# A change to a kernel

A Trainium2 kernel in raw Bass. Each change is traced through the code before it is run; then its result is given, and at the end why.

## The inputs

From the reference program:

~~~python
kernel_name = 'mk_xattn_seq_d1_seqx_r2_aae670'
_drawn_inputs = setup_inputs
def setup_inputs(seed: int=0):
    np.random.seed(seed)
    _w = jnp.asarray
    def _rec_inputs():
        import jax
        import jax.numpy as jnp
        _rk = jax.random.key(seed)
        x = -0.000125 + 0.9999 * jax.random.normal(jax.random.fold_in(_rk, 1), (8, 100, 1024), jnp.float32)
        _lenS = 100 - jax.random.randint(jax.random.fold_in(_rk, 7), (8,), 0, max(1, 100 // 4) + 1, jnp.int32)
        _lenS2 = 722 - jax.random.randint(jax.random.fold_in(_rk, 8), (8,), 0, max(1, 722 // 4) + 1, jnp.int32)
        _ctx_1024P = jax.random.normal(jax.random.fold_in(_rk, 11), (8, 16, 512), jnp.float32)
        _ctx_1024c = jax.random.dirichlet(jax.random.fold_in(_rk, 511), 0.3 * jnp.ones((16,), jnp.float32), (8, 722))
        _ctx_1024t = jnp.einsum('bsk,bkd->bsd', _ctx_1024c, _ctx_1024P)
        _ctx_1024t = _ctx_1024t * jax.lax.rsqrt(jnp.mean(jnp.square(_ctx_1024t)) + 1e-12) * 0.953939
        ctx_1024 = 4.13588e-05 + 0.999923 * (_ctx_1024t + 0.3 * jax.random.normal(jax.random.fold_in(_rk, 611), (8, 722, 512), jnp.float32))
        return (x, ctx_1024)
    x, ctx_1024 = _rec_inputs()
    def _L0_xattn_setup():
        import jax, jax.numpy as jnp
        import numpy as np
        EPS = 1e-06
        def _rmsnorm(x, w):
            var = jnp.mean(jnp.square(x), axis=-1, keepdims=True)
            return x * jax.lax.rsqrt(var + EPS) * w
        key = jax.random.key(seed)
        ks = jax.random.split(key, 6)
        B, N, M = (4, 2048, 1024)
        d_model, memory_dim = (1024, 512)
        hidden_states = jax.random.normal(ks[0], (B, N, d_model), dtype=jnp.float32)
        memory = jax.random.normal(ks[1], (B, M, memory_dim), dtype=jnp.float32)
        W_mem = jax.random.normal(ks[2], (d_model, memory_dim), dtype=jnp.float32) / np.sqrt(memory_dim)
        W_gate = jax.random.normal(ks[3], (d_model, 2 * d_model), dtype=jnp.float32) / np.sqrt(2 * d_model)
        b_gate = jax.random.normal(ks[4], (d_model,), dtype=jnp.float32) * 0.01
        norm_w = jnp.ones((d_model,), dtype=jnp.float32)
        return {'hidden_states': hidden_states, 'memory': memory, 'W_mem': W_mem, 'W_gate': W_gate, 'b_gate': b_gate, 'norm_w': norm_w}
    _L0_xattn_all = _L0_xattn_setup()
    _L0_xattn_in = {k: v for k, v in _L0_xattn_all.items() if k in ('W_mem', 'W_gate', 'b_gate', 'norm_w')}
    del _L0_xattn_all
    return {'x': x, 'ctx_1024': ctx_1024, 'L0_xattn_W_mem': _L0_xattn_in['W_mem'], 'L0_xattn_W_gate': _L0_xattn_in['W_gate'], 'L0_xattn_b_gate': _L0_xattn_in['b_gate'], 'L0_xattn_norm_w': _L0_xattn_in['norm_w']}
def setup_inputs(seed=0):
    import zlib
    import numpy as np
    out = dict(_drawn_inputs(seed))
    spreads = {'L0_xattn_norm_w': (1.0, 0.2)}
    factors = {'L0_xattn_b_gate': 50.344}
    for name, (base, spread) in spreads.items():
        noise = np.random.default_rng([zlib.crc32(name.encode()), seed]).standard_normal(out[name].shape)
        drawn = base * np.exp(spread * noise) if base else spread * noise
        out[name] = jnp.asarray(drawn.astype(out[name].dtype))
    for name, factor in factors.items():
        out[name] = (out[name] * factor).astype(out[name].dtype)
    return out
~~~

## The kernel

This version passes the check below. Parts that the changes do not touch are left out, as marked.

~~~python
from contextlib import ExitStack
import concourse.bass as bass
from concourse import mybir
B, N, D = 8, 100, 1024
M, C = 722, 512
P = 128
R = B * N
H = R // 2
KD, KC = D // P, C // P
MT = M // P
ML = M - MT * P
MH = M // 2
BANK = 512
WB = KD * P
EPS = 1e-6
WARM_UP = 34
FIRST, CHUNK = 416, 128
ROWS2, LATE = (R - FIRST) // CHUNK, R - CHUNK
FC = FIRST // 4
TURN = ((0, 1), (2, 3), (5, 4))
J_MEM = 0
J_GX = J_MEM + KD // 2
J_MC = J_GX + KD
J_G2 = J_MC + KD // 2
STEPS = [(0, 0, FIRST), (1, 0, FIRST), (0, FIRST, R)] + [(t, 0, FIRST) for t in range(2, KD)] \
    + [(t, FIRST, R) for t in range(1, KD - 1)] + [(KD - 1, FIRST, LATE), (KD - 1, LATE, R)]
LAST = len(STEPS) - 1
END0 = STEPS.index((KD - 1, 0, FIRST))
W_HOME = (2, 6, 0, 3, 4, 5, 1, 2)
SPLIT_AT = {n: n + 2 for n in range(KD - 2)}
def build(nc, xT, ctxT, ctxN, w_mem, w_gate_x, w_mem_t, w_gate_mc, b_gate, norm_w, outT, out_rows):
    F32, F32R = mybir.dt.float32, mybir.dt.float32r
    ALU, ACT, AX = mybir.AluOpType, mybir.ActivationFunctionType, mybir.AxisListType
    top = ExitStack()
    with top:
        def sb(scope, name, shape, dt=F32):
            return scope.enter_context(nc.sbuf_tensor(name, shape, dt))
        def sem(name):
            return top.enter_context(nc.semaphore(name))
# ... lines 40 to 43 left out
        acc = sb(top, "acc", [P, KD, R])
# ... lines 45 to 47 left out
        ident = sb(top, "ident", [P, P])
        bias_t = sb(top, "bias_t", [P, KD])
        norm_t = sb(top, "norm_t", [P, KD])
# ... lines 51 to 64 left out
            pt_hi = sb(attn, "pt_hi", [P, MT + 1, N], F32R)
            pt_lo = sb(attn, "pt_lo", [P, MT + 1, N], F32R)
            pc = sb(attn, "pc", [N, C])
        mc = sb(top, "mc", [P, KD, R])
        x_again = sb(top, "x_again", [P, KD, R])
        gate = sb(top, "gate", [P, 2, BANK])
        square = sb(top, "square", [P, 2, BANK])
        square_sum = sb(top, "square_sum", [P, R])
        mean_w = sb(top, "mean_w", [P, 1])
        ones = sb(top, "ones", [P, P])
        minus_half = sb(top, "minus_half", [P, 4])
        rms = sb(top, "rms", [FC, 4])
        rms_late = sb(top, "rms_late", [CHUNK, ROWS2])
        rms_diag = sb(top, "rms_diag", [FC, 4, FC])
        w_hi.append(sb(top, "w_hi2", [P, WB], F32R))
        w_lo.append(sb(top, "w_lo2", [P, WB], F32R))
        q_flat = [a.rearrange("p k r -> p (k r)") for a in (q_hi, q_lo)]
        for i in range(3):
            w_hi.append(q_flat[0][:, i * WB:(i + 1) * WB])
            w_lo.append(q_flat[1][:, i * WB:(i + 1) * WB])
        w_hi.append(sb(top, "w_hi3", [P, WB], F32R))
        w_lo.append(sb(top, "w_lo3", [P, WB], F32R))
        row_out = x_again.rearrange("p k r -> p (k r)")[0:CHUNK, 0:ROWS2 * D]
        ps = top.enter_context(nc.psum_tensor("ps", [P, 8 * BANK], F32))
        def bank(i, cols, rows=P, at=0):
            return ps[0:rows, i * BANK + at:i * BANK + at + cols]
        scores = ps[0:N, 0:2 * (BANK + 1)].rearrange("p (h m) -> p h m", h=2)[:, :, 0:MH]
        GXB, PTB, PTB5, PCB = 2, 4, 5, 6
        G2B, RIB = 4, 3
        def late_mean(i, n=1):
            return bank(6, n, CHUNK, 8 + i) if i < ROWS2 - 1 else bank(7, n, CHUNK, BANK - 1)
        def gate_bank(n):
            r0, r1 = STEPS[n][1:]
            return bank(G2B + n % 2, r1 - r0)
        x_in = [sem(f"x_in{k}") for k in range(KD)]
        x_second_in, second_hi_done, second_lo_done = sem("x_second_in"), sem("second_hi_done"), sem("second_lo_done")
        x_first_in, w_first_in = sem("x_first_in"), [sem(f"w_first_in{i}") for i in range(2)]
        w_in = [sem(f"w_in{s}") for s in range(2)]
        ct_in = [sem(f"ct_in{s}") for s in range(2)]
        cn_in = [sem(f"cn_in{s}") for s in range(2)]
        const_in = sem("const_in")
        xa_in = sem("xa_in")
        stored = sem("stored")
# ... lines 108 to 123 left out
        gate_made = sem("gate_made")
# ... lines 125 to 132 left out
        mc_saved = sem("mc_saved")
        gate_summed, seeded = sem("gate_summed"), sem("seeded")
        gate_done = sem("gate_done")
        gated, fused = sem("gated"), sem("fused")
        squared, weighted = sem("squared"), sem("weighted")
        summed = sem("summed")
        mean_copied = sem("mean_copied")
        rooted, late_rooted = sem("rooted"), sem("late_rooted")
        diag_done = sem("diag_done")
        inv_made = sem("inv_made")
        mean_w_set = sem("mean_w_set")
        late_mean_made = sem("late_mean_made")
        late_squared = sem("late_squared")
        turned = sem("turned")
        out_done = sem("out_done")
        row_left, row_right = sem("row_left"), sem("row_right")
        ct_rows = ctxT.rearrange("b c m -> (b c) m")
        cn_rows = ctxN.rearrange("b m c -> (b m) c")
        wgx_rows = w_gate_x.rearrange("t p n -> (t p) n")
        out_v = outT.rearrange("(k p) r -> p k r", p=P)
        block = top.enter_context(nc.Block())
        @block.sync
        def _(sp):
            def load_x(k):
                sp.dma_start(acc[:, k, :], xT[k * P:(k + 1) * P, :]).then_inc(x_in[k], 16)
            def load_w(j, src, slot):
                if not isinstance(j, int) or j >= 2:
                    sp.wait_ge(w_lo_done, j - 1)
                sp.dma_start(w_stage[:, slot, :], src).then_inc(w_in[slot], 16)
            def load_ctxT(b, first=False):
                for s in range(2):
                    if not first:
                        sp.wait_ge(ct_lo_done, 2 * b - 1 + s)
                    sp.dma_start(ct_stage[:, 2 * s:2 * s + 2, :],
                                 ct_rows[bass.ds(b * C + s * 2 * P, 2 * P), :]
                                 .rearrange("(k p) m -> p k m", p=P)).then_inc(ct_in[s], 16)
            def load_ctx(b, first=False):
                if not first:
                    sp.wait_ge(cn_lo_done, 2 * b - 1)
                sp.dma_start(cn_stage[:, 0:3, :], cn_rows[bass.ds(b * M, 3 * P), :]
                             .rearrange("(t p) c -> p t c", p=P)).then_inc(cn_in[0], 16)
                if not first:
                    sp.wait_ge(cn_lo_done, 2 * b)
                sp.dma_start(cn_stage[:, 3:MT, :], cn_rows[bass.ds(b * M + 3 * P, (MT - 3) * P), :]
                             .rearrange("(t p) c -> p t c", p=P)).then_inc(cn_in[1], 16)
                sp.dma_start(cn_stage[0:ML, MT, :],
                             cn_rows[bass.ds(b * M + MT * P, ML), :]).then_inc(cn_in[1], 16)
            sp.dma_start(acc[:, 0, 0:H], xT[0:P, 0:H]).then_inc(x_first_in, 16)
            for i in range(2):
                cols = slice(i * C // 2, (i + 1) * C // 2)
                sp.dma_start(w_stage[:, 0, cols], w_mem[0][:, cols]).then_inc(w_first_in[i], 16)
            sp.dma_start(acc[:, 0, H:R], xT[0:P, H:R]).then_inc(x_in[0], 16)
            sp.dma_start(w_stage[:, 0, C:WB], w_mem[0][:, C:WB]).then_inc(w_in[0], 16)
            sp.dma_start(acc[:, 1, 0:H], xT[P:2 * P, 0:H]).then_inc(x_second_in, 16)
            sp.dma_start(acc[:, 1, H:R], xT[P:2 * P, H:R]).then_inc(x_in[1], 16)
            load_x(2)
            load_w(1, w_mem[1], 1)
# ... lines 190 to 197 left out
            load_ctx(0, first=True)
            sp.dma_start(bias_t[:, :], b_gate).then_inc(const_in, 16)
            sp.dma_start(norm_t[:, :], norm_w).then_inc(const_in, 16)
            load_w(J_GX, w_gate_x[0], 0)
            load_w(J_GX + 1, w_gate_x[1], 1)
            def ahead(b, slot):
                load_w(J_GX + 2 + b, wgx_rows[bass.ds((b + 2) * P, P), :], slot)
                load_ctxT(b + 1)
                load_ctx(b + 1)
# ... lines 207 to 210 left out
            load_ctx(B - 1)
            load_w(J_MC + 1, w_mem_t[1], 1)
            load_w(J_MC + 2, w_mem_t[2], 0)
            load_w(J_MC + 3, w_mem_t[3], 1)
            load_w(J_G2, w_gate_mc[0], 0)
            sp.wait_ge(mc_made, 1)
            sp.dma_start(x_again[:, :, :], xT.rearrange("(k p) r -> p k r", p=P)).then_inc(xa_in, 16)
            for t in range(1, KD):
                load_w(J_G2 + t, w_gate_mc[t], t % 2)
            for k in range(0, KD, 2):
                sp.wait_ge(out_done, k + 2)
                sp.dma_start(out_v[:, k:k + 2, :], acc[:, k:k + 2, 0:FIRST]).then_inc(stored, 16)
            for i in range(ROWS2):
                sp.wait_ge(row_left, i + 1)
                sp.wait_ge(row_right, i + 1)
                sp.dma_start(out_rows[i * CHUNK:(i + 1) * CHUNK, :],
                             row_out[:, i * D:(i + 1) * D]).then_inc(stored, 16)
            sp.wait_ge(stored, 16 * (KD // 2 + ROWS2))
        @block.tensor
        def _(pe):
            def three(outs, weight, stream, first, last, onto=False):
                (wh, wl), done = weight, None
                for wgt, part in ((wh, 0), (wh, 1), (wl, 0)):
                    for h, o in enumerate(outs):
                        done = nc.tensor.matmul(o, wgt, stream[h][part],
                                                start=first and wgt is wh and part == 0,
                                                stop=last and wgt is wl, skip_group_check=onto)
                return done
            def w_tile(slot, i):
                return w_hi[slot][:, i * P:(i + 1) * P], w_lo[slot][:, i * P:(i + 1) * P]
            def halves(hi, lo, k):
                return [(hi[:, k, h * H:(h + 1) * H], lo[:, k, h * H:(h + 1) * H]) for h in range(2)]
# ... lines 243 to 295 left out
            def gate_x(slot, k0, k1):
                for k in range(k0, k1):
                    last = three([bank(GXB, H), bank(GXB + 1, H)], w_tile(slot, k),
                                 halves(act_hi, act_lo, k), k == 0, k == KD - 1)
                return last
            def step(b, slot, cuts):
                def fill(i):
                    if cuts[i] < cuts[i + 1]:
                        last = gate_x(slot, cuts[i], cuts[i + 1])
                        if cuts[i + 1] == KD:
                            last.then_inc(w_used, 1)
# ... lines 307 to 350 left out
            def mc_block(q, slot, free, first_tile=0):
                pe.wait_ge(w_lo_done, J_MC + 1 + q)
                for u in range(first_tile, 2):
                    if free:
                        pe.wait_ge(mc_saved, 2 * q + u - 1)
                    for k in range(KC):
                        done = three([bank(2 * u, H), bank(2 * u + 1, H)], w_tile(slot, u * KC + k),
                                     halves(q_hi, q_lo, k), k == 0, k == KC - 1)
                    done.then_inc(mc_made, 1)
            pe.wait_ge(w_lo_done, J_MC + 1)
            for h in range(2):
                pe.wait_ge(at_lo_done, B // 2 if h == 0 else B)
                for k in range(KC):
                    done = three([bank(h, H)], w_tile(0, k), [halves(q_hi, q_lo, k)[h]], k == 0, k == KC - 1)
# ... lines 365 to 369 left out
            mc_block(3, 1, True)
            def gate_mc(n, after=None, work=None):
                t, r0, r1 = STEPS[n]
                pe.wait_ge(w_lo_done, J_G2 + 1 + t)
                if n >= 2:
                    pe.wait_ge(seeded, n - 1)
                for k in range(KD):
                    if n == 0:
                        pe.wait_ge(mc_lo_done, k + 1)
                    done = three([gate_bank(n)], w_tile(W_HOME[t], k), [(act_hi[:, k, r0:r1], act_lo[:, k, r0:r1])],
                                 k == 0 and n < 2, k == KD - 1, onto=n >= 2)
                    if k == after:
                        work()
                done.then_inc(gate_made, 1)
            def mean_first():
                pe.wait_ge(summed, END0 + 1)
                for i in range(4):
                    done = nc.tensor.matmul(bank(6, 1, FC, i), square_sum[:, i * FC:(i + 1) * FC], mean_w[:, :],
                                            start=True, stop=True)
                done.then_inc(mean_made, 1)
            def inverse():
                pe.wait_ge(diag_done, 4)
                for i in range(4):
                    done = nc.tensor.matmul(bank(RIB, FC, P, i * FC), ones[0:FC, :], rms_diag[:, i, :],
                                            start=True, stop=True)
                done.then_inc(inv_made, 1)
            def late_sums(i):
                at = FIRST + i * CHUNK
                return square_sum[:, at:at + CHUNK]
            def turn(i, t0, t1):
                at = FIRST + i * CHUNK
                for t in range(t0, t1):
                    done = nc.tensor.transpose(bank(TURN[i][t // 4], P, CHUNK, t % 4 * P), acc[:, t, at:at + CHUNK],
                                               ident[:, :])
                return done
            for n in range(END0 + 2):
                gate_mc(n)
            gate_mc(END0 + 2, 4, mean_first)
            gate_mc(END0 + 3, 4, inverse)
            for n in range(END0 + 4, LAST + 1):
                gate_mc(n)
            pe.wait_ge(summed, LAST)
            for i in range(ROWS2 - 1):
                done = nc.tensor.matmul(late_mean(i), late_sums(i), mean_w[:, :], start=True, stop=True)
            done.then_inc(late_mean_made, 1)
            pe.wait_ge(weighted, LAST)
            turn(0, 0, KD).then_inc(turned, 1)
            pe.wait_ge(late_squared, 1)
            nc.tensor.matmul(late_mean(ROWS2 - 1), late_sums(ROWS2 - 1), mean_w[:, :], start=True, stop=False)
            nc.tensor.matmul(late_mean(ROWS2 - 1), square[:, LAST % 2, 0:CHUNK], mean_w[:, :],
                             start=False, stop=True).then_inc(late_mean_made, 1)
            pe.wait_ge(out_done, KD)
            turn(1, 0, KD).then_inc(turned, 1)
            pe.wait_ge(weighted, LAST + 1)
            turn(2, 0, KD).then_inc(turned, 1)
        @block.scalar
        def _(act):
            def split_w(j, slot, free=None, home=None):
                act.wait_ge(w_in[slot], 8 * (j - slot) + 16)
                if free is not None:
                    act.wait_ge(*free)
                elif not isinstance(j, int) or j >= 2:
                    act.wait_ge(w_used, j - 1)
                home = slot if home is None else home
                nc.scalar.activation(w_hi[home][:, :], w_stage[:, slot, :], ACT.Copy).then_inc(w_hi_done, 1)
            def split_x(k):
                act.wait_ge(x_in[k], 16)
                nc.scalar.activation(act_hi[:, k, :], acc[:, k, :], ACT.Copy).then_inc(x_hi_done, 1)
            def split_ctxT(b):
                if not isinstance(b, int) or b > 0:
                    act.wait_ge(scores_made, 2 * b)
                for s in range(2):
                    act.wait_ge(ct_in[s], 16 * b + 16)
                    nc.scalar.activation(ct_hi[:, 2 * s:2 * s + 2, :], ct_stage[:, 2 * s:2 * s + 2, :],
                                         ACT.Copy).then_inc(ct_hi_done, 1)
            def split_ctx(b, part):
                if part == 0:
                    if not isinstance(b, int) or b > 0:
                        act.wait_ge(pc_made, b)
                    act.wait_ge(cn_in[0], 16 * b + 16)
                    nc.scalar.activation(cn_hi[:, 0:3, :], cn_stage[:, 0:3, :], ACT.Copy).then_inc(cn_hi_done, 1)
                else:
                    act.wait_ge(cn_in[1], 32 * b + 32)
                    nc.scalar.activation(cn_hi[:, 3:MT, :], cn_stage[:, 3:MT, :], ACT.Copy)
                    nc.scalar.activation(cn_hi[0:ML, MT, :], cn_stage[0:ML, MT, :],
                                         ACT.Copy).then_inc(cn_hi_done, 1)
            act.wait_ge(x_first_in, 16)
            nc.scalar.activation(act_hi[:, 0, 0:H], acc[:, 0, 0:H], ACT.Copy).then_inc(first_hi_done, 1)
            for i in range(2):
                cols = slice(i * C // 2, (i + 1) * C // 2)
                act.wait_ge(w_first_in[i], 16)
                nc.scalar.activation(w_hi[0][:, cols], w_stage[:, 0, cols], ACT.Copy).then_inc(first_hi_done, 1)
            act.wait_ge(x_in[0], 16)
            nc.scalar.activation(act_hi[:, 0, H:R], acc[:, 0, H:R], ACT.Copy).then_inc(x_hi_done, 1)
            act.wait_ge(w_in[0], 16)
            nc.scalar.activation(w_hi[0][:, C:WB], w_stage[:, 0, C:WB], ACT.Copy).then_inc(w_hi_done, 1)
            act.wait_ge(x_second_in, 16)
            nc.scalar.activation(act_hi[:, 1, 0:H], acc[:, 1, 0:H], ACT.Copy).then_inc(second_hi_done, 1)
            act.wait_ge(x_in[1], 16)
            nc.scalar.activation(act_hi[:, 1, H:R], acc[:, 1, H:R], ACT.Copy).then_inc(x_hi_done, 1)
            split_x(2)
            split_w(1, 1)
# ... lines 472 to 482 left out
            for h in range(2):
                for c in range(KC):
# ... lines 485 to 488 left out
                    nc.scalar.activation(q_hi[:, c, h * H:(h + 1) * H], bank(c + 4 * h, H),
                                         ACT.Copy).then_inc(q_hi_done, 1)
            def save_gate(b):
                nc.scalar.activation(acc[:, bass.ds(b, 1), 0:H].rearrange("p k r -> p (k r)"), bank(GXB, H),
                                     ACT.Copy).then_inc(gx_saved, 1)
            def step(b, slot, more):
# ... lines 495 to 502 left out
                nc.scalar.activation(pt_hi[:, 0:MT, :], bank(PTB, MT * N).rearrange("p (t n) -> p t n", n=N),
                                     ACT.Copy)
                nc.scalar.activation(pt_hi[0:ML, MT, :], bank(PTB5, N, ML, KC * N), ACT.Copy).then_inc(pt_hi_done, 1)
                if more:
                    split_ctxT(b + 1)
                act.wait_ge(pc_made, b + 1)
                act.wait_ge(inv_set, b + 1)
                nc.scalar.activation(pc[:, :], bank(PCB, C, N), ACT.Copy,
                                     scale=row_inv[:, :]).then_inc(pc_scaled, 1)
                act.wait_ge(pcT_made, b + 1)
                if more:
                    save_gate(b)
                nc.scalar.activation(q_hi[:, :, bass.ds(b * N, N)],
                                     bank(PTB5, KC * N).rearrange("p (c n) -> p c n", n=N),
                                     ACT.Copy).then_inc(at_hi_done, 1)
                if not more:
                    act.wait_ge(w_used, J_GX + 1 + b)
# ... lines 520 to 527 left out
            def mc_tile(k, u):
                act.wait_ge(mc_made, k + 1)
                src = ps[:, 2 * u * BANK:(2 * u + 2) * BANK].rearrange("p (h m) -> p h m", h=2)[:, :, 0:H]
                nc.scalar.activation(act_hi[:, bass.ds(k, 1), :].rearrange("p k (h r) -> p (k h) r", h=2), src,
                                     ACT.Copy)
                nc.scalar.activation(mc[:, bass.ds(k, 1), :].rearrange("p k (h r) -> p (k h) r", h=2), src,
                                     ACT.Copy).then_inc(mc_saved, 1)
            def split_gate_w(t):
                if t < 2:
                    free = (mc_made, 1)
                elif t < 7:
                    free = (mc_made, 6 if t == 2 else KD)
                else:
                    free = (gate_made, 3)
                split_w(J_G2 + t, t % 2, free, W_HOME[t])
# ... lines 543 to 549 left out
            def sigmoid(n):
                t, r0, r1 = STEPS[n]
                part = gate[:, n % 2, 0:r1 - r0]
                if n < 2:
                    act.wait_ge(gate_summed, n + 1)
                else:
                    act.wait_ge(fused, n - 1)
                    act.wait_ge(gate_made, n + 1)
                nc.scalar.activation(part, part if n < 2 else gate_bank(n), ACT.Sigmoid,
                                     bias=bias_t[:, t:t + 1]).then_inc(gate_done, 1)
            def seed(n):
                t, r0, r1 = STEPS[n]
                act.wait_ge(gate_done, n - 1)
                nc.scalar.activation(gate_bank(n), acc[:, t, r0:r1], ACT.Copy).then_inc(seeded, 1)
            def weigh(n):
                t, r0, r1 = STEPS[n]
                nc.scalar.activation(acc[:, t, r0:r1], acc[:, t, r0:r1], ACT.Copy,
                                     scale=norm_t[:, t:t + 1]).then_inc(weighted, 1)
            def finish(n):
                t, r0, r1 = STEPS[n]
                act.wait_ge(fused, n + 1)
                if n >= 2:
                    act.wait_ge(summed, n - 1)
                nc.scalar.activation(square[:, n % 2, 0:r1 - r0], acc[:, t, r0:r1], ACT.Square).then_inc(squared, 1)
                act.wait_ge(squared, n + 1)
                weigh(n)
            act.wait_ge(gx_saved, 2 * B)
            for n in range(LAST + 1):
                if n in SPLIT_AT:
                    split_gate_w(SPLIT_AT[n])
                early = n == END0 + 1 or n >= LAST - 1
                if early:
                    finish(n - 1)
                sigmoid(n)
                if n + 2 <= LAST:
                    seed(n + 2)
                if n > 0 and not early:
                    finish(n - 1)
            act.wait_ge(late_squared, 1)
            weigh(LAST)
            for i in range(ROWS2):
                act.wait_ge(late_rooted, 1 + (i == ROWS2 - 1))
                act.wait_ge(turned, i + 1)
                nc.scalar.activation(row_out[:, i * D:i * D + BANK], bank(TURN[i][0], BANK, CHUNK), ACT.Copy,
                                     scale=rms_late[:, i:i + 1]).then_inc(row_left, 1)
        @block.vector
        def _(dve):
            def minus(out, whole, hi):
                return nc.vector.tensor_tensor(out, whole, hi.bitcast(F32), ALU.subtract)
            def split_w(j, slot, home=None):
                dve.wait_ge(w_hi_done, j + 1)
                home = slot if home is None else home
                minus(w_lo[home][:, :], w_stage[:, slot, :], w_hi[home][:, :]).then_inc(w_lo_done, 1)
            def split_x(k):
                dve.wait_ge(x_hi_done, k + 1)
                minus(act_lo[:, k, :], acc[:, k, :], act_hi[:, k, :]).then_inc(x_lo_done, 1)
            def split_ctxT(b):
                for s in range(2):
                    dve.wait_ge(ct_hi_done, 2 * b + s + 1)
                    minus(ct_lo[:, 2 * s:2 * s + 2, :], ct_stage[:, 2 * s:2 * s + 2, :],
                          ct_hi[:, 2 * s:2 * s + 2, :]).then_inc(ct_lo_done, 1)
            def split_ctx(b, part):
                dve.wait_ge(cn_hi_done, 2 * b + part + 1)
                if part == 0:
                    minus(cn_lo[:, 0:3, :], cn_stage[:, 0:3, :], cn_hi[:, 0:3, :]).then_inc(cn_lo_done, 1)
                else:
                    minus(cn_lo[:, 3:MT, :], cn_stage[:, 3:MT, :], cn_hi[:, 3:MT, :])
                    minus(cn_lo[0:ML, MT, :], cn_stage[0:ML, MT, :], cn_hi[0:ML, MT, :]).then_inc(cn_lo_done, 1)
            nc.vector.memset(idle_work[:, :], 0.0).then_inc(idle_work_set, 1)
            dve.wait_ge(first_hi_done, 1)
            minus(act_lo[:, 0, 0:H], acc[:, 0, 0:H], act_hi[:, 0, 0:H]).then_inc(first_lo_done, 1)
            for i in range(2):
                cols = slice(i * C // 2, (i + 1) * C // 2)
                dve.wait_ge(first_hi_done, i + 2)
                minus(w_lo[0][:, cols], w_stage[:, 0, cols], w_hi[0][:, cols]).then_inc(first_lo_done, 1)
            dve.wait_ge(x_hi_done, 1)
            minus(act_lo[:, 0, H:R], acc[:, 0, H:R], act_hi[:, 0, H:R]).then_inc(x_lo_done, 1)
            dve.wait_ge(w_hi_done, 1)
            minus(w_lo[0][:, C:WB], w_stage[:, 0, C:WB], w_hi[0][:, C:WB]).then_inc(w_lo_done, 1)
            dve.wait_ge(second_hi_done, 1)
            minus(act_lo[:, 1, 0:H], acc[:, 1, 0:H], act_hi[:, 1, 0:H]).then_inc(second_lo_done, 1)
            dve.wait_ge(x_hi_done, 2)
            minus(act_lo[:, 1, H:R], acc[:, 1, H:R], act_hi[:, 1, H:R]).then_inc(x_lo_done, 1)
            split_x(2)
            split_w(1, 1)
# ... lines 635 to 650 left out
            def save_gate(b):
                dve.wait_ge(w_used, J_GX + 1 + b)
                nc.vector.tensor_copy(acc[:, bass.ds(b, 1), H:R].rearrange("p k r -> p (k r)"),
                                      bank(GXB + 1, H)).then_inc(gx_saved, 1)
            def step(b, slot, more):
                for h in range(2):
                    dve.wait_ge(scores_made, 2 * b + h + 1)
                    nc.vector.reduce_max(top_score[:, h:h + 1], bank(h, MH + 1, N), AX.X).then_inc(top_found, 1)
                dve.wait_ge(top_found, 2 * b + 2)
                nc.vector.tensor_scalar(neg_top[:, :], top_score[:, 0:1], top_score[:, 1:2],
# ... lines 661 to 688 left out
            def mc_tile(k, u):
                dve.wait_ge(mc_saved, k + 1)
                minus(*(a[:, bass.ds(k, 1), :].rearrange("p k r -> p (k r)") for a in (act_lo, mc, act_hi)))\
                    .then_inc(mc_lo_done, 1)
            def split_gate_w(t):
                split_w(J_G2 + t, t % 2, W_HOME[t])
# ... lines 695 to 703 left out
            def sum_squares(n):
                rows = square_sum[:, slice(*STEPS[n][1:])]
                dve.wait_ge(squared, n + 1)
                if n > 0:
                    dve.wait_ge(summed, n)
                nc.vector.tensor_tensor(rows, rows, square[:, n % 2, 0:rows.shape[1]], ALU.add).then_inc(summed, 1)
            def gate_sum(n):
                t, r0, r1 = STEPS[n]
                dve.wait_ge(gate_made, n + 1)
                nc.vector.tensor_tensor(gate[:, n % 2, 0:r1 - r0], gate_bank(n), acc[:, t, r0:r1],
                                        ALU.add).then_inc(gate_summed, 1)
            def gate_times(n):
                t, r0, r1 = STEPS[n]
                part = gate[:, n % 2, 0:r1 - r0]
                dve.wait_ge(gate_done, n + 1)
                nc.vector.tensor_tensor(part, part, mc[:, t, r0:r1], ALU.mult).then_inc(gated, 1)
            def fuse(n):
                t, r0, r1 = STEPS[n]
                dve.wait_ge(gated, n + 1)
                nc.vector.tensor_tensor(acc[:, t, r0:r1], gate[:, n % 2, 0:r1 - r0], x_again[:, t, r0:r1],
                                        ALU.add).then_inc(fused, 1)
            def diagonals():
                dve.wait_ge(rooted, 1)
                for i in range(4):
                    nc.vector.tensor_scalar(rms_diag[:, i, :], ident[0:FC, 0:FC], rms[:, i:i + 1], None,
                                            ALU.mult).then_inc(diag_done, 1)
            def output(k):
                rows = acc[:, k, 0:FIRST]
                nc.vector.tensor_tensor(rows, rows, bank(RIB, FIRST), ALU.mult).then_inc(out_done, 1)
            for n in range(END0 + 1):
                if n < 2:
# ... lines 735 to 744 left out
            dve.wait_ge(mean_made, 1)
            nc.vector.tensor_scalar(rms[:, :], bank(6, 4, FC), EPS, None, ALU.add).then_inc(mean_copied, 1)
            diagonals()
            done = 0
            for n in range(END0 + 2, LAST):
                gate_times(n)
                fuse(n)
                sum_squares(n - 1)
                if n == END0 + 3:
                    dve.wait_ge(weighted, END0 + 1)
                    dve.wait_ge(inv_made, 1)
                while done < min(KD, 2 * (n - END0 - 2)):
                    output(done)
                    done += 1
            sum_squares(LAST - 1)
            def late_mean_plus_eps(late, at, n):
                dve.wait_ge(late_mean_made, late + 1)
                nc.vector.tensor_scalar(rms_late[:, at:at + n], late_mean(at, n), EPS, None,
                                        ALU.add).then_inc(mean_copied, 1)
            gate_times(LAST)
            late_mean_plus_eps(0, 0, ROWS2 - 1)
            fuse(LAST)
            part = acc[:, KD - 1, LATE:R]
            dve.wait_ge(fused, LAST + 1)
            nc.vector.tensor_tensor(square[:, LAST % 2, 0:CHUNK], part, part, ALU.mult).then_inc(late_squared, 1)
            def right_half(i):
                dve.wait_ge(late_rooted, 1 + (i == ROWS2 - 1))
                dve.wait_ge(turned, i + 1)
                nc.vector.tensor_scalar(row_out[:, i * D + BANK:(i + 1) * D], bank(TURN[i][1], BANK, CHUNK),
                                        rms_late[:, i:i + 1], None, ALU.mult).then_inc(row_right, 1)
            late_mean_plus_eps(1, ROWS2 - 1, 1)
            for i in range(ROWS2):
                right_half(i)
        @block.gpsimd
        def _(pool):
            nc.gpsimd.memset(ident[:, :], 0.0).then_inc(ident_zeroed, 1)
            pool.wait_ge(ident_zeroed, 1)
            nc.gpsimd.affine_select(out=ident[:, :], in_=ident[:, :], compare_op=ALU.not_equal, fill=1.0,
                                    base=0, pattern=[[-1, P]], channel_multiplier=1).then_inc(consts_set, 1)
            pool.wait_ge(mean_w_set, 4)
            pool.wait_ge(mean_copied, 1)
            nc.gpsimd.tensor_tensor(rms[:, :], rms[:, :], minus_half[0:FC, :], ALU.pow).then_inc(rooted, 1)
            for late, at, n in ((0, 0, ROWS2 - 1), (1, ROWS2 - 1, 1)):
                pool.wait_ge(mean_copied, late + 2)
                part = rms_late[:, at:at + n]
                nc.gpsimd.tensor_tensor(part, part, minus_half[0:CHUNK, 0:n], ALU.pow).then_inc(late_rooted, 1)
def kernel(x, ctx_1024, L0_xattn_W_mem, L0_xattn_W_gate, L0_xattn_b_gate, L0_xattn_norm_w):
    import numpy as np
    import concourse.bacc as bacc
    from concourse.bass_utils import run_bass_kernel_spmd
    x, ctx, wm, wg = (np.asarray(a) for a in (x, ctx_1024, L0_xattn_W_mem, L0_xattn_W_gate))
    wg = wg.reshape(KD, P, 2, KD, P).transpose(2, 0, 4, 3, 1)
    arrays = {
        "xT": x.reshape(R, D).T,
        "ctxT": ctx.transpose(0, 2, 1),
        "ctxN": ctx,
        "w_mem": wm.reshape(KD // 2, 2, P, C).transpose(0, 2, 1, 3).reshape(KD // 2, P, WB),
        "w_gate_x": wg[0].reshape(KD, P, WB),
        "w_mem_t": wm.reshape(KD // 2, 2, P, KC, P).transpose(0, 4, 1, 3, 2).reshape(KD // 2, P, WB),
        "w_gate_mc": wg[1].reshape(KD, P, WB),
        "b_gate": np.asarray(L0_xattn_b_gate).reshape(KD, P).T,
        "norm_w": np.asarray(L0_xattn_norm_w).reshape(KD, P).T,
    }
    arrays = {k: np.ascontiguousarray(v) for k, v in arrays.items()}
    nc = bacc.Bacc("TRN2", target_bir_lowering=False, num_devices=1)
    args = [nc.dram_tensor(k, v.shape, mybir.dt.from_np(v.dtype), kind="ExternalInput").ap()
            for k, v in arrays.items()]
    out = nc.dram_tensor("outT", (D, FIRST), mybir.dt.float32, kind="ExternalOutput").ap()
    out_rows = nc.dram_tensor("out_rows", (R - FIRST, D), mybir.dt.float32, kind="ExternalOutput").ap()
    build(nc, *args, out, out_rows)
    got = run_bass_kernel_spmd(nc, [arrays], core_ids=[0]).results[0]
    return np.concatenate([got["outT"].T, got["out_rows"]]).reshape(B, N, D)
~~~

## The check

Each version is built for the chip and then run in the instruction-level simulator with its race detector on. The run must end, and the outputs must be finite and agree with the reference within bounds. A version can fail by a data race, a semaphore race, a deadlock, NaN or inf, wrong values, a read of memory that it has not written, or a refusal by the build. The simulator fills memory that was never written with NaN and refuses most reads of bytes that still belong to an earlier tile.

## Change 1, to the kernel above

~~~diff
--- before.py
+++ after.py
@@ -14,16 +14,18 @@
 WB = KD * P
 EPS = 1e-6
 WARM_UP = 34
-FIRST, CHUNK = 416, 128
-ROWS2, LATE = (R - FIRST) // CHUNK, R - CHUNK
+FIRST, SMALL = 512, 32
+CHUNKS = ((FIRST, FIRST + P), (FIRST + P, FIRST + 2 * P), (R - SMALL, R))
+PAIRS = P // SMALL
+NC = len(CHUNKS)
 FC = FIRST // 4
-TURN = ((0, 1), (2, 3), (5, 4))
+TURN, TURN_SMALL = ((0, 1), (2, 3)), 7
 J_MEM = 0
 J_GX = J_MEM + KD // 2
 J_MC = J_GX + KD
 J_G2 = J_MC + KD // 2
 STEPS = [(0, 0, FIRST), (1, 0, FIRST), (0, FIRST, R)] + [(t, 0, FIRST) for t in range(2, KD)] \
-    + [(t, FIRST, R) for t in range(1, KD - 1)] + [(KD - 1, FIRST, LATE), (KD - 1, LATE, R)]
+    + [(t, FIRST, R) for t in range(1, KD)]
 LAST = len(STEPS) - 1
 END0 = STEPS.index((KD - 1, 0, FIRST))
 W_HOME = (2, 6, 0, 3, 4, 5, 1, 2)
@@ -74,7 +76,9 @@
         ones = sb(top, "ones", [P, P])
         minus_half = sb(top, "minus_half", [P, 4])
         rms = sb(top, "rms", [FC, 4])
-        rms_late = sb(top, "rms_late", [CHUNK, ROWS2])
+        rms_late = sb(top, "rms_late", [P, NC])
+        small = sb(top, "small", [P, 2, P])
+        small_sum = sb(top, "small_sum", [P, 2, P])
         rms_diag = sb(top, "rms_diag", [FC, 4, FC])
         w_hi.append(sb(top, "w_hi2", [P, WB], F32R))
         w_lo.append(sb(top, "w_lo2", [P, WB], F32R))
@@ -84,15 +88,17 @@
             w_lo.append(q_flat[1][:, i * WB:(i + 1) * WB])
         w_hi.append(sb(top, "w_hi3", [P, WB], F32R))
         w_lo.append(sb(top, "w_lo3", [P, WB], F32R))
-        row_out = x_again.rearrange("p k r -> p (k r)")[0:CHUNK, 0:ROWS2 * D]
+        row_out = x_again.rearrange("p k r -> p (k r)")[:, 0:2 * D + D // PAIRS]
         ps = top.enter_context(nc.psum_tensor("ps", [P, 8 * BANK], F32))
         def bank(i, cols, rows=P, at=0):
             return ps[0:rows, i * BANK + at:i * BANK + at + cols]
         scores = ps[0:N, 0:2 * (BANK + 1)].rearrange("p (h m) -> p h m", h=2)[:, :, 0:MH]
         GXB, PTB, PTB5, PCB = 2, 4, 5, 6
         G2B, RIB = 4, 3
-        def late_mean(i, n=1):
-            return bank(6, n, CHUNK, 8 + i) if i < ROWS2 - 1 else bank(7, n, CHUNK, BANK - 1)
+        def late_mean(i):
+            return bank(6, 1, P, 8 + i)
+        def small_part(t):
+            return small[:, t % 2, t // 2 * SMALL:(t // 2 + 1) * SMALL]
         def gate_bank(n):
             r0, r1 = STEPS[n][1:]
             return bank(G2B + n % 2, r1 - r0)
@@ -142,7 +148,6 @@
         inv_made = sem("inv_made")
         mean_w_set = sem("mean_w_set")
         late_mean_made = sem("late_mean_made")
-        late_squared = sem("late_squared")
         turned = sem("turned")
         out_done = sem("out_done")
         row_left, row_right = sem("row_left"), sem("row_right")
@@ -220,12 +225,16 @@
             for k in range(0, KD, 2):
                 sp.wait_ge(out_done, k + 2)
                 sp.dma_start(out_v[:, k:k + 2, :], acc[:, k:k + 2, 0:FIRST]).then_inc(stored, 16)
-            for i in range(ROWS2):
+            for i in range(NC):
                 sp.wait_ge(row_left, i + 1)
                 sp.wait_ge(row_right, i + 1)
-                sp.dma_start(out_rows[i * CHUNK:(i + 1) * CHUNK, :],
-                             row_out[:, i * D:(i + 1) * D]).then_inc(stored, 16)
-            sp.wait_ge(stored, 16 * (KD // 2 + ROWS2))
+                if i < NC - 1:
+                    sp.dma_start(out_rows[i * P:(i + 1) * P, :],
+                                 row_out[:, i * D:(i + 1) * D]).then_inc(stored, 16)
+                else:
+                    sp.dma_start(out_rows[i * P:i * P + SMALL, :].rearrange("r (u c) -> u r c", u=PAIRS),
+                                 row_out[:, i * D:i * D + D // PAIRS]).then_inc(stored, 16)
+            sp.wait_ge(stored, 16 * (KD // 2 + NC))
         @block.tensor
         def _(pe):
             def three(outs, weight, stream, first, last, onto=False):
@@ -393,14 +402,20 @@
                     done = nc.tensor.matmul(bank(RIB, FC, P, i * FC), ones[0:FC, :], rms_diag[:, i, :],
                                             start=True, stop=True)
                 done.then_inc(inv_made, 1)
-            def late_sums(i):
-                at = FIRST + i * CHUNK
-                return square_sum[:, at:at + CHUNK]
+            def chunk_mean(i):
+                a, b = CHUNKS[i]
+                sums, last = (square_sum[:, a:b], square[:, LAST % 2, a - FIRST:b - FIRST]) if i < NC - 1                     else (small_sum[:, 0, :], small_sum[:, 1, :])
+                pe.wait_ge(squared, LAST + 1 + i)
+                nc.tensor.matmul(late_mean(i), sums, mean_w[:, :], start=True, stop=False)
+                nc.tensor.matmul(late_mean(i), last, mean_w[:, :], start=False, stop=True).then_inc(late_mean_made, 1)
             def turn(i, t0, t1):
-                at = FIRST + i * CHUNK
+                a, b = CHUNKS[i]
                 for t in range(t0, t1):
-                    done = nc.tensor.transpose(bank(TURN[i][t // 4], P, CHUNK, t % 4 * P), acc[:, t, at:at + CHUNK],
-                                               ident[:, :])
+                    done = nc.tensor.transpose(bank(TURN[i][t // 4], P, P, t % 4 * P), acc[:, t, a:b], ident[:, :])
+                return done
+            def turn_small():
+                for j in range(2):
+                    done = nc.tensor.transpose(bank(TURN_SMALL, P, P, j * P), small[:, j, :], ident[:, :])
                 return done
             for n in range(END0 + 2):
                 gate_mc(n)
@@ -408,20 +423,18 @@
             gate_mc(END0 + 3, 4, inverse)
             for n in range(END0 + 4, LAST + 1):
                 gate_mc(n)
-            pe.wait_ge(summed, LAST)
-            for i in range(ROWS2 - 1):
-                done = nc.tensor.matmul(late_mean(i), late_sums(i), mean_w[:, :], start=True, stop=True)
-            done.then_inc(late_mean_made, 1)
             pe.wait_ge(weighted, LAST)
-            turn(0, 0, KD).then_inc(turned, 1)
-            pe.wait_ge(late_squared, 1)
-            nc.tensor.matmul(late_mean(ROWS2 - 1), late_sums(ROWS2 - 1), mean_w[:, :], start=True, stop=False)
-            nc.tensor.matmul(late_mean(ROWS2 - 1), square[:, LAST % 2, 0:CHUNK], mean_w[:, :],
-                             start=False, stop=True).then_inc(late_mean_made, 1)
+            turn(0, 0, KD - 1)
             pe.wait_ge(out_done, KD)
-            turn(1, 0, KD).then_inc(turned, 1)
-            pe.wait_ge(weighted, LAST + 1)
-            turn(2, 0, KD).then_inc(turned, 1)
+            turn(1, 0, KD - 1)
+            pe.wait_ge(summed, LAST + 1)
+            for i in range(NC - 1):
+                chunk_mean(i)
+                pe.wait_ge(weighted, LAST + 1 + i)
+                turn(i, KD - 1, KD).then_inc(turned, 1)
+            chunk_mean(NC - 1)
+            pe.wait_ge(weighted, LAST + NC)
+            turn_small().then_inc(turned, 1)
         @block.scalar
         def _(act):
             def split_w(j, slot, free=None, home=None):
@@ -563,6 +576,9 @@
                 nc.scalar.activation(gate_bank(n), acc[:, t, r0:r1], ACT.Copy).then_inc(seeded, 1)
             def weigh(n):
                 t, r0, r1 = STEPS[n]
+                if r1 == R:
+                    nc.scalar.activation(small_part(t), acc[:, t, R - SMALL:R], ACT.Copy, scale=norm_t[:, t:t + 1])
+                    r1 = R - SMALL
                 nc.scalar.activation(acc[:, t, r0:r1], acc[:, t, r0:r1], ACT.Copy,
                                      scale=norm_t[:, t:t + 1]).then_inc(weighted, 1)
             def finish(n):
@@ -574,10 +590,10 @@
                 act.wait_ge(squared, n + 1)
                 weigh(n)
             act.wait_ge(gx_saved, 2 * B)
-            for n in range(LAST + 1):
+            for n in range(LAST):
                 if n in SPLIT_AT:
                     split_gate_w(SPLIT_AT[n])
-                early = n == END0 + 1 or n >= LAST - 1
+                early = n == END0 + 1
                 if early:
                     finish(n - 1)
                 sigmoid(n)
@@ -585,12 +601,32 @@
                     seed(n + 2)
                 if n > 0 and not early:
                     finish(n - 1)
-            act.wait_ge(late_squared, 1)
-            weigh(LAST)
-            for i in range(ROWS2):
-                act.wait_ge(late_rooted, 1 + (i == ROWS2 - 1))
+            finish(LAST - 1)
+            act.wait_ge(gate_made, LAST + 1)
+            act.wait_ge(fused, LAST - 1)
+            for a, b in CHUNKS:
+                at = slice(a - FIRST, b - FIRST)
+                nc.scalar.activation(gate[:, LAST % 2, at], gate_bank(LAST)[:, at], ACT.Sigmoid,
+                                     bias=bias_t[:, KD - 1:KD]).then_inc(gate_done, 1)
+            act.wait_ge(summed, LAST - 1)
+            for i, (a, b) in enumerate(CHUNKS):
+                part = acc[:, KD - 1, a:b]
+                act.wait_ge(fused, LAST + 1 + i)
+                if i < NC - 1:
+                    nc.scalar.activation(square[:, LAST % 2, a - FIRST:b - FIRST], part,
+                                         ACT.Square).then_inc(squared, 1)
+                else:
+                    nc.scalar.activation(small_sum[:, 1, :].rearrange("p (u r) -> p u r", u=PAIRS),
+                                         part.unsqueeze(1).to_broadcast([P, PAIRS, SMALL]),
+                                         ACT.Square).then_inc(squared, 1)
+                act.wait_ge(squared, LAST + 1 + i)
+                nc.scalar.activation(part if i < NC - 1 else small_part(KD - 1), part, ACT.Copy,
+                                     scale=norm_t[:, KD - 1:KD]).then_inc(weighted, 1)
+            for i in range(NC):
+                act.wait_ge(late_rooted, i + 1)
                 act.wait_ge(turned, i + 1)
-                nc.scalar.activation(row_out[:, i * D:i * D + BANK], bank(TURN[i][0], BANK, CHUNK), ACT.Copy,
+                turned_left = bank(TURN[i][0], BANK) if i < NC - 1 else bank(TURN_SMALL, P)
+                nc.scalar.activation(row_out[:, i * D:i * D + turned_left.shape[1]], turned_left, ACT.Copy,
                                      scale=rms_late[:, i:i + 1]).then_inc(row_left, 1)
         @block.vector
         def _(dve):
@@ -757,24 +793,32 @@
                     output(done)
                     done += 1
             sum_squares(LAST - 1)
-            def late_mean_plus_eps(late, at, n):
-                dve.wait_ge(late_mean_made, late + 1)
-                nc.vector.tensor_scalar(rms_late[:, at:at + n], late_mean(at, n), EPS, None,
-                                        ALU.add).then_inc(mean_copied, 1)
-            gate_times(LAST)
-            late_mean_plus_eps(0, 0, ROWS2 - 1)
-            fuse(LAST)
-            part = acc[:, KD - 1, LATE:R]
-            dve.wait_ge(fused, LAST + 1)
-            nc.vector.tensor_tensor(square[:, LAST % 2, 0:CHUNK], part, part, ALU.mult).then_inc(late_squared, 1)
+            dve.wait_ge(summed, LAST)
+            nc.vector.tensor_copy(small_sum[:, 0, :].rearrange("p (u r) -> p u r", u=PAIRS),
+                                  square_sum[:, R - SMALL:R].unsqueeze(1).to_broadcast([P, PAIRS, SMALL]))                .then_inc(summed, 1)
+            for i, (a, b) in enumerate(CHUNKS):
+                part = gate[:, LAST % 2, a - FIRST:b - FIRST]
+                dve.wait_ge(gate_done, LAST + 1 + i)
+                nc.vector.tensor_tensor(part, part, mc[:, KD - 1, a:b], ALU.mult).then_inc(gated, 1)
+                dve.wait_ge(gated, LAST + 1 + i)
+                nc.vector.tensor_tensor(acc[:, KD - 1, a:b], part, x_again[:, KD - 1, a:b],
+                                        ALU.add).then_inc(fused, 1)
+            def late_mean_plus_eps(i):
+                dve.wait_ge(late_mean_made, i + 1)
+                nc.vector.tensor_scalar(rms_late[:, i:i + 1], late_mean(i), EPS, None, ALU.add).then_inc(mean_copied, 1)
             def right_half(i):
-                dve.wait_ge(late_rooted, 1 + (i == ROWS2 - 1))
+                dve.wait_ge(late_rooted, i + 1)
                 dve.wait_ge(turned, i + 1)
-                nc.vector.tensor_scalar(row_out[:, i * D + BANK:(i + 1) * D], bank(TURN[i][1], BANK, CHUNK),
+                turned_right = bank(TURN[i][1], BANK) if i < NC - 1 else bank(TURN_SMALL, P, P, P)
+                cols = turned_right.shape[1]
+                nc.vector.tensor_scalar(row_out[:, i * D + cols:i * D + 2 * cols], turned_right,
                                         rms_late[:, i:i + 1], None, ALU.mult).then_inc(row_right, 1)
-            late_mean_plus_eps(1, ROWS2 - 1, 1)
-            for i in range(ROWS2):
-                right_half(i)
+            late_mean_plus_eps(0)
+            late_mean_plus_eps(1)
+            right_half(0)
+            late_mean_plus_eps(2)
+            right_half(1)
+            right_half(2)
         @block.gpsimd
         def _(pool):
             nc.gpsimd.memset(ident[:, :], 0.0).then_inc(ident_zeroed, 1)
@@ -784,10 +828,10 @@
             pool.wait_ge(mean_w_set, 4)
             pool.wait_ge(mean_copied, 1)
             nc.gpsimd.tensor_tensor(rms[:, :], rms[:, :], minus_half[0:FC, :], ALU.pow).then_inc(rooted, 1)
-            for late, at, n in ((0, 0, ROWS2 - 1), (1, ROWS2 - 1, 1)):
-                pool.wait_ge(mean_copied, late + 2)
-                part = rms_late[:, at:at + n]
-                nc.gpsimd.tensor_tensor(part, part, minus_half[0:CHUNK, 0:n], ALU.pow).then_inc(late_rooted, 1)
+            for i in range(NC):
+                pool.wait_ge(mean_copied, i + 2)
+                part = rms_late[:, i:i + 1]
+                nc.gpsimd.tensor_tensor(part, part, minus_half[:, 0:1], ALU.pow).then_inc(late_rooted, 1)
 def kernel(x, ctx_1024, L0_xattn_W_mem, L0_xattn_W_gate, L0_xattn_b_gate, L0_xattn_norm_w):
     import numpy as np
     import concourse.bacc as bacc
~~~

### Trace

1. Hunks in order.
- Constants: `FIRST` 416→512, `CHUNKS` = (512,640), (640,768), (768,800), `PAIRS`=4, `NC`=3, `FC`=128. `TURN_SMALL`=7. The last tile becomes one step.
- Buffers: `rms_late` [128,3], new `small` and `small_sum` [128,2,128], `row_out` 2304 columns.
- `late_mean(i)`: always bank 6, column 8+i. `small_part(t)` is new and `late_squared` is removed.
- SP: three row stores, the last a rearranged 32-row one.
- PE: `chunk_mean`, `turn`, `turn_small`, new tail order.
- ACT: `weigh` splits off 32 rows, the loop stops at `LAST`-1, and a chunked tail follows.
- DVE: broadcast copy into `small_sum`, chunked tail, three `late_mean_plus_eps`. Pool: three powers.

2. Steps. The list is 0:(0,0,512), 1:(1,0,512), 2:(0,512,800), 3..8: tiles 2..7 at 0..512, 9..14: tiles 1..6 at 512..800, 15:(7,512,800). So `LAST`=15 and `END0`=8. `gate_bank` needs at most 512 fp32, one whole bank. The `mean_first` outputs have 128 rows, and `RIB` holds 4*128=512 columns. All fit.

3. Space. Visible or implied long-lived buffers per partition: `acc` 25600, `act_hi`/`act_lo` 51200, `q_hi`/`q_lo` 25600, `w_stage` 8192, `w_hi`/`w_lo` slots 0 and 1 16384, `ident`, bias and norm 576. Together 127552. After the attention scope: `mc` and `x_again` 51200, `gate` and `square` 8192, `square_sum` 3200, weights 2 and 3 16384, `ones` 512, `rms_diag` 2048, `small` and `small_sum` 2048, the tiny ones about 48. Together 83632. The sum is 211184 against about 212992. Some allocations are left out (partly left out: step), so the total cannot be closed; nothing printed exceeds the limit.

4. Does the DVE loop still produce eight outputs? `for n in range(END0 + 2, LAST)` runs n=10..14, with limit `min(KD, 2 * (n - END0 - 2))` = 0, 2, 4, 6, 8. `out_done` reaches 8, so the PE wait `out_done, KD` and the SP waits are met.

5. ACT loop. n=0..14, and `seed(n + 2)` reaches 15 at n=13. `finish(13)` is called at n=14 and `finish(14)` after the loop. Before the tail `gate_done`, `squared` and `weighted` stand at 15 by count. `finish(14)` needs `fused`>=15, which DVE gives at n=14 from `gate_done`>=15, issued in the loop. No cycle.

6. Tail counts. Sigmoid chunks raise `gate_done` to 16, 17, 18; DVE waits `LAST + 1 + i` = 16, 17, 18. DVE raises `gated` and `fused` to the same numbers, ACT waits `fused` 16..18, and raises `squared` and `weighted` to 16..18. PE waits `squared` 16+i, `weighted` 16 and 17, then `LAST + NC`=18. `summed` is 15 after `sum_squares(14)`, and the copy into `small_sum[:, 0, :]` makes 16, the PE wait. Pool waits `mean_copied` 2, 3, 4. All reachable.

7. Slot reuse. `gate[:, 1]` was last used by step 13, and `act.wait_ge(fused, LAST - 1)` asks 14, fuse 13 complete. `square[:, 1]` was last read by `sum_squares(13)`, and `act.wait_ge(summed, LAST - 1)` asks 14. `acc[:, 7, 512:800]` was the seed source; ACT's `seed(15)` precedes the PE matmul and `gate_made`>=16, so DVE's overwrite after `gate_done` follows it.

8. Who writes `small` before PE reads it? `weigh` for steps 2 and 9..14 fills tiles 0..6, and the tail writes `small_part(KD - 1)`. Tile t lands at [t%2, 32*(t//2)], so the eight pieces fill all 2*128 columns. `weigh`'s first instruction has no increment, but the second, on the strict-FIFO ScalarE queue, carries `weighted`; PE waits for 18. `small_sum[:, 1]` is filled by the broadcast Square before `squared`=18. No unwritten byte found.

9. Layout. Transposing `small[:, j, :]` gives partition u*32+r, column j*128+p, channel (2u+j)*128+p. Left and right make 256 contiguous channels at u*256, and the store `"r (u c) -> u r c"` walks u, r, c in the same order as 128 partitions. The split of dims is on the DRAM side, where the Trainium skill's DMA page allows it. Shapes [4,32,256] and [128,256] differ, with equal element counts; the Trainium skill does not say whether the builder objects.

10. Values. `chunk_mean` sums `square_sum` (steps before 15) plus the step 15 squares, first matmul `start=True`, second accumulating. A later chunk's `start=True` clears bank 6 bits, but the earlier group has finished. The means are right.

11. PSUM bank 6: can PE write it while DVE reads it? DVE runs `late_mean_plus_eps(0)` after `late_mean_made`>=1, reading bank 6 column 8 on all 128 partitions. PE, after `chunk_mean(0)`, waits `weighted`>=16, transposes into bank 1, waits `squared`>=17, and writes bank 6 column 9. `squared`=17 depends on `fused`=17, which DVE issues before that read. The read's own increment, `mean_copied`, goes to Pool and then `late_rooted`, which PE never awaits before `chunk_mean(1)` or `chunk_mean(2)`. Nothing orders them. The Trainium skill's PSUM page states that a PE write and a VectorE access to one bank and quadrant collide even at disjoint columns. The removed version kept the last mean in bank 7, apart from the means being read in bank 6.

12. Bank 7: ACT reads `bank(TURN_SMALL, P)` and DVE reads `bank(TURN_SMALL, P, P, P)`. Both wait only `late_rooted`>=3 and `turned`>=3, so they can start together, on the same bank and quadrants. The same page counts ScalarE-read with VectorE-read as a collision. For i=0 and 1 the two halves use different banks, (0,1) and (2,3), so only the small chunk has this.

13. Remaining reuse. `turn(1)` into bank 3 follows `out_done`>=8. `chunk_mean(0)` in bank 6 follows `summed`>=16, hence DVE's earlier read for `rms`. `row_out` covers `x_again` tiles 0..2, whose last fuse lies far behind `fused`. The three row stores plus four give 7*16 on `stored`.

14. Weighing. Counts, slots and layout hold, with no hang and no wrong value found. The fault met first is the unordered PE write and DVE read in bank 6, followed by the ACT and DVE reads in bank 7. The columns are disjoint, so a check by bytes alone would let them through; a check by bank would report them. The forecast is a PSUM bank conflict, with a pass as the alternative.

Verdict before the run: it fails with a data race (chance of passing: 39 in 100).

### Result

The version failed with a data race.

~~~text
PsumBankConflict: PSUM bank conflict (core 0): PE WRITE(ps) and the earlier DVE READ(ps) both use PSUM bank 6, partitions 0-31, and nothing orders them: the earlier instruction is DVE instruction #229 and engine PE is only synchronized with DVE instructions through #226.
Prior Instruction I-2931 : DVE TensorScalarPtr wait:S[late_mean_made]>=1 out=[dt.float32@rms_late_set:[[3, 128], [1, 1]]] in=[dt.float32@ps_set+3080:[[4096, 128], [1, 1]], 0.000001] op0=AluOpType.add reverse0=False op1=AluOpType.bypass reverse1=False apply_transpose=False is_tensor_scalar_addr=False is_scalar_tensor_tensor=False is_tensor_tensor_scan=False negate_second_output=False  update:S[mean_copied]++1
Current Instruction I-1983 :  PE Matmult wait:S[squared]>=17 out=[dt.float32@ps_set+3081:[[4096, 128], [1, 1]]] in=[dt.float32@mean_w_set:[[1, 128], [1, 1]], dt.float32@square_sum_set+640:[[800, 128], [1, 128]]] start_tensor_calc=True stop_tensor_calc=False tile_size=(128, 128) tile_position=(0, 0) 
~~~

## Trying a fix

Step 11 found this: Matmult I-1983, after `squared` 17, writes bank 6 column 9 (3081) while `TensorScalarPtr` #229 may read column 8; PE knows DVE through #226. A `mean_copied` wait in `chunk_mean` covers every mean. Step 12's bank 7 reads need two banks; bank 4 is free.

~~~diff
--- before.py
+++ after.py
@@ -20,5 +20,5 @@
 NC = len(CHUNKS)
 FC = FIRST // 4
-TURN, TURN_SMALL = ((0, 1), (2, 3)), 7
+TURN, TURN_SMALL = ((0, 1), (2, 3)), (7, 4)
 J_MEM = 0
 J_GX = J_MEM + KD // 2
@@ -407,4 +407,5 @@
                 sums, last = (square_sum[:, a:b], square[:, LAST % 2, a - FIRST:b - FIRST]) if i < NC - 1                     else (small_sum[:, 0, :], small_sum[:, 1, :])
                 pe.wait_ge(squared, LAST + 1 + i)
+                pe.wait_ge(mean_copied, i + 1)
                 nc.tensor.matmul(late_mean(i), sums, mean_w[:, :], start=True, stop=False)
                 nc.tensor.matmul(late_mean(i), last, mean_w[:, :], start=False, stop=True).then_inc(late_mean_made, 1)
@@ -416,5 +417,5 @@
             def turn_small():
                 for j in range(2):
-                    done = nc.tensor.transpose(bank(TURN_SMALL, P, P, j * P), small[:, j, :], ident[:, :])
+                    done = nc.tensor.transpose(bank(TURN_SMALL[j], P), small[:, j, :], ident[:, :])
                 return done
             for n in range(END0 + 2):
@@ -626,5 +627,5 @@
                 act.wait_ge(late_rooted, i + 1)
                 act.wait_ge(turned, i + 1)
-                turned_left = bank(TURN[i][0], BANK) if i < NC - 1 else bank(TURN_SMALL, P)
+                turned_left = bank(TURN[i][0], BANK) if i < NC - 1 else bank(TURN_SMALL[0], P)
                 nc.scalar.activation(row_out[:, i * D:i * D + turned_left.shape[1]], turned_left, ACT.Copy,
                                      scale=rms_late[:, i:i + 1]).then_inc(row_left, 1)
@@ -810,5 +811,5 @@
                 dve.wait_ge(late_rooted, i + 1)
                 dve.wait_ge(turned, i + 1)
-                turned_right = bank(TURN[i][1], BANK) if i < NC - 1 else bank(TURN_SMALL, P, P, P)
+                turned_right = bank(TURN[i][1], BANK) if i < NC - 1 else bank(TURN_SMALL[1], P)
                 cols = turned_right.shape[1]
                 nc.vector.tensor_scalar(row_out[:, i * D + cols:i * D + 2 * cols], turned_right,
~~~

`mean_copied` reaches 1 with `rms`, then 2 and 3 after the first two late reads, so each bank 6 write follows the previous read. DVE makes those copies before anything that needs the next mean, so no cycle arises. Bank 4 was last read by sigmoid 14, before `weighted` 18. ACT then reads bank 7 and DVE bank 4. A later fault in the row store or values could still be hidden; a pass is much likelier. Chance of passing: 87 in 100.

The patched version passed the check.

The run confirms that the patched version builds and ends with right values and no reported conflict; it was not run on a chip. The patch cures both faults. The bank 7 hunk was not tested alone. PE gives up preparing the next mean while DVE reads the last one. At i=0 the wait repeats what `summed`>=16 implies. The last mean could instead use bank 5, which ACT has finished reading by `squared`>=18, but that would replace the wait only at i=2: the mean at i=1 would still need it in bank 6. This was not tried.

## Why change 1 failed

The deciding rule, on the Trainium skill's PSUM page and in the check, goes by bank and quadrant, not by address. In the first kernel, both late means in bank 6 were written before their one `late_mean_made` increment, and the last mean went to bank 7. By that page a chip would be harmed whenever the two accesses overlap: an error is raised and the read may be wrong. How often they would overlap was not measured.

The trace in hindsight. Step 11 decided it, with the right pair, bank and missing wait, and it holds. The recounts agree: `LAST`=15, `END0`=8, 127552+83632=211184 bytes, and the counts up to 18.

Step 3 rested partly on left-out allocations. The patched version keeps the same buffers and the same row store, which settles the space doubt of step 3 and the store-shape doubt of step 9 for the build and simulator.

The second fault, ACT and DVE reading bank 7 together in step 12, was never reached by the failing run, which stopped at bank 6. The patched version does not have it, because the small chunk's halves sit in banks 7 and 4 through `TURN_SMALL`.

To carry over. When a batch of small PSUM results that one engine wrote before another read them is split into a write-read pipeline, check for each later write that it is ordered after the earlier read of the same bank and quadrant, by a wait of its own or through others, even at disjoint columns.
